# A change to a kernel

A Trainium2 kernel in raw Bass. Each change is traced through the code before it is run; then its result is given, and at the end why.

## The kernel

This version passes the check below. Parts that the changes do not touch are left out, as marked.

~~~python
from contextlib import ExitStack
import concourse.bass as bass
from concourse import mybir
F32 = mybir.dt.float32
F32R = mybir.dt.float32r
I32 = mybir.dt.int32
ALU = mybir.AluOpType
ACT = mybir.ActivationFunctionType
AXX = mybir.AxisListType.X
P = 128
EPS = 1e-5
LOG_EPS = 1e-8
# ... lines 13 to 15 left out
I, F, G, O = range(4)
def sync_names(nc, ctx, names):
    return {n: ctx.enter_context(nc.semaphore(n)) for n in names.split()}
def four_layers(nc, x_in, adj, adjT, Wg0, bg0, Wg1, bg1, WihT, WhhT, bihT, bhhT, WqkvT, Wo, W2, bias2,
                WlvT, a_col, WoutT, src_row, src_col, dst_row, dst_col, out):
    B = x_in.shape[0]
    T = C = P
    SKIPS = WihT.shape[1] // (4 * P)
    HEADS = a_col.shape[1]
    DH = C // HEADS
    E = src_row.shape[1]
    EC = E // P
    NB = 16
    TURNS = B // NB
    with ExitStack() as ctx:
        def sb(name, shape, dt=F32):
            return ctx.enter_context(nc.sbuf_tensor(name, shape, dt))
        passed = ctx.enter_context(nc.semaphore("passed"))
        def wait_apart(eng, sem, value):
            eng.wait_ge(sem, value)
            eng.sem_inc(passed, 1)
        def scope():
            stack = ctx.enter_context(ExitStack())
            return stack, lambda name, shape, dt=F32: stack.enter_context(nc.sbuf_tensor(name, shape, dt))
        x = sb("x", [P, B, C])
        ps = ctx.enter_context(nc.psum_tensor("ps", [P, 8, 512], F32))
        ident = sb("ident", [P, P])
        ones = sb("ones", [P, P])
        w_g = sb("w_g", [P, 2, P])
        cut0 = sb("cut0", [P, P])
        add1 = sb("add1", [P, P])
        b_lstm = sb("b_lstm", [P, SKIPS * 4])
        adjT_sb = sb("adjT_sb", [P, P])
        m_qk = sb("m_qk", [P, P])
        w_vo = sb("w_vo", [P, P])
        adj_causal = sb("adj_causal", [P, P])
        adj_ul = sb("adj_ul", [P, 2, P])
        diag_col = sb("diag_col", [P, 1])
        w2_hi = sb("w2_hi", [P, 3 * P], F32R)
        w2_lo = sb("w2_lo", [P, 3 * P], F32R)
        bias2_bc = sb("bias2_bc", [P, P])
# ... lines 57 to 63 stand in the diff
        hot_sd = sb("hot_sd", [P, E], F32R)
        hot_sT = sb("hot_sT", [P, EC, P])
        hot_dT = sb("hot_dT", [P, EC, P])
        same = sb("same", [P, EC, E])
        cut_f = sb("cut_f", [P, E])
        cut_b = sb("cut_b", [P, E])
        log_a = sb("log_a", [P, EC])
        half = sb("half", [P, NB])
        stats = sb("stats", [P, NB, 6])
        mv = sb("mv", [P, NB, 2])
        rstd = sb("rstd", [P, NB])
        shift = sb("shift", [P, NB])
        hn = sb("hn", [P, NB, C])
        def norm_stats(b0, k, n, done, slot=0):
            for j in range(k, k + n):
                nc.vector.bn_stats(stats[:, slot + j],
                                   x[:, bass.ds(b0 + j, 1), :].rearrange("p a c -> p (a c)")).then_inc(done, 1)
        def norm_aggr(k, n, done):
            for j in range(k, k + n):
                nc.vector.bn_aggr(mv[:, j], stats[:, j]).then_inc(done, 1)
        def norm_apply(b0, k, n, done, slot=0):
            for j in range(k, k + n):
                nc.vector.tensor_scalar(hn[:, slot + j], x[:, bass.ds(b0 + j, 1), :].rearrange("p a c -> p (a c)"),
                                        mv[:, slot + j, 0:1], rstd[:, slot + j:slot + j + 1], ALU.subtract,
                                        ALU.mult).then_inc(done, 1)
        GB = NB // 2
# ... lines 90 to 97 left out
        def make_rstd(pool, i, g):
            wait_apart(pool, sa(g, "a_aggr"), i * GB + GB)
            r = rstd[:, g * GB:(g + 1) * GB]
            nc.gpsimd.tensor_scalar(r, mv[:, g * GB:(g + 1) * GB, 1], EPS, None, ALU.add).then_inc(sa(g, "a_var"), 1)
            pool.wait_ge(sa(g, "a_var"), i + 1)
            nc.gpsimd.tensor_tensor(r, r, half[:, 0:GB], ALU.pow).then_inc(sa(g, "a_rstd"), 1)
            sh = shift[:, g * GB:(g + 1) * GB]
            nc.gpsimd.tensor_scalar(sh, mv[:, g * GB:(g + 1) * GB, 0], -1.0, None, ALU.mult).then_inc(
# ... lines 106 to 108 left out
            nc.gpsimd.tensor_tensor(sh, sh, r, ALU.mult).then_inc(sa(g, "a_shift"), 1)
        def relu_norm(act, i, g, k, n):
            if k == 0:
                act.wait_ge(sa(g, "a_shift"), i + 1)
            for j in range(g * GB + k, g * GB + k + n):
                nc.scalar.activation(hn[:, j], x[:, bass.ds(turn_start(i) + j, 1), :].rearrange("p a c -> p (a c)"),
                                     ACT.Relu, bias=shift[:, j:j + 1], scale=rstd[:, j:j + 1]).then_inc(
                                         sa(g, "a_hn"), 1)
# ... lines 117 to 119 left out
        part, tmp = scope()
# ... lines 121 to 132 left out
        a_sb = tmp("a_sb", [P, HEADS])
# ... lines 134 to 147 left out
        S = sync_names(nc, ctx, "ld_e ld_x0 ld_lstm ld_w ld_x1 ld_x pool_made dve_made w_high w_low pool_link dve_link "
                                "act_link pe_srt pe_w pe_b0 pe_adj")
        with nc.Block() as block:
            @block.sync
            def _(sp):
                ends = ((ends_row[:, 0], src_row.to_broadcast([P, E])), (ends_row[:, 1], dst_row.to_broadcast([P, E])),
                        (ends_col[:, 0], src_col), (ends_col[:, 1], dst_col))
                for dst, s in ends:
                    sp.dma_start(dst, s).then_inc(S["ld_e"], 16)
                sp.dma_start(x[:, 0:NB, :], x_in[0:NB].rearrange("b t c -> t b c")).then_inc(S["ld_x0"], 16)
                for dst, s in ((w_raw[:, 0], WihT), (w_raw[:, 1], WhhT), (b_ih[:], bihT), (b_hh[:], bhhT)):
                    sp.dma_start(dst, s).then_inc(S["ld_lstm"], 16)
                for dst, s in ((adj_sb[:], adj), (adjT_sb[:], adjT), (w_g[:, 0], Wg0), (w_g[:, 1], Wg1),
# ... lines 161 to 165 left out
                    sp.dma_start(dst, s).then_inc(S["ld_w"], 16)
# ... lines 167 to 174 left out
            def _(pool):
                n = [0]
                def link(ins):
                    n[0] += 1
                    ins.then_inc(S["pool_link"], 1)
                    pool.wait_ge(S["pool_link"], n[0])
# ... lines 181 to 184 left out
                nc.gpsimd.memset(ones[:], 1.0).then_inc(S["pool_made"], 1)
                link(nc.gpsimd.memset(ident[:], 0.0))
                link(nc.gpsimd.memset(half[:], -0.5))
                link(nc.gpsimd.affine_select(out=ident[:], in_=ident[:], compare_op=ALU.not_equal, fill=1.0, base=0,
# ... lines 189 to 192 left out
                link(nc.gpsimd.affine_select(out=adj_diag[:], in_=adjT_sb[:], compare_op=ALU.is_equal, fill=0.0,
                                             base=0, pattern=[[1, P]], channel_multiplier=-1))
                nc.gpsimd.memset(log_a[:], 0.0).then_inc(S["pool_made"], 1)
                pool.wait_ge(S["w_high"], 2)
                nc.gpsimd.tensor_tensor(lo_all[1], w_all[1], hi_all[1].bitcast(F32), ALU.subtract).then_inc(
                    S["w_low"], 1)
                link(nc.gpsimd.affine_select(out=adj_causal[:], in_=adj_sb[:], compare_op=ALU.is_ge, fill=NEG,
                                             base=0, pattern=[[-1, P]], channel_multiplier=1))
                link(nc.gpsimd.affine_select(out=adj_ul[:, 0], in_=adjT_sb[:], compare_op=ALU.is_gt, fill=0.0,
# ... lines 202 to 210 stand in the diff
                n = [0]
                def link(ins):
                    n[0] += 1
                    ins.then_inc(S["dve_link"], 1)
                    dve.wait_ge(S["dve_link"], n[0])
                dve.wait_ge(S["ld_e"], n_e)
                dve.wait_ge(S["pool_made"], 1)
                link(nc.vector.tensor_copy(ends_rowf[:], ends_row[:]))
                link(nc.vector.tensor_copy(ends_colf[:].rearrange("p c k -> p k c"), ends_col[:]))
                link(nc.vector.scalar_tensor_tensor(key_row[:], ends_rowf[:, 0], float(E), iota_e[:],
                                                    ALU.mult, ALU.add))
                link(nc.vector.scalar_tensor_tensor(key_col[:], ends_colf[:, :, 0], float(E), iota_p[:],
                                                    ALU.mult, ALU.add))
# ... lines 224 to 272 left out
                nc.vector.tensor_scalar(rank[:], rank[:], LOG_EPS, None, ALU.add).then_inc(S["dve_made"], 1)
# ... lines 274 to 276 left out
            def _(act):
# ... lines 278 to 280 left out
                for k in range(2):
                    nc.scalar.activation(hi_all[k], w_all[k], ACT.Copy).then_inc(S["w_high"], 1)
                act.wait_ge(S["ld_w"], n_w)
                nc.scalar.activation(lv_hi[:], w_lv[:], ACT.Copy).then_inc(S["w_high"], 1)
                nc.scalar.activation(w2_hi[:], w2_sb[:].rearrange("p k o -> p (k o)"), ACT.Copy).then_inc(S["w_high"], 1)
                act.wait_ge(S["dve_made"], 4)
                act.wait_ge(S["pool_made"], 2)
                nc.scalar.activation(log_a[:], rank[:], ACT.Ln).then_inc(S["act_link"], 1)
# ... lines 289 to 383 left out
        with nc.Block() as block:
# ... lines 385 to 397 left out
            def _(dve):
                def norm_piece(i, g, n):
                    if n in STATS_AT:
                        if (g, n) == (0, min(STATS_AT)):
                            dve.wait_ge(*(ld_x1 if isinstance(i, int) and i == 1 else ld_x))
# ... lines 403 to 406 left out
                def item(i, g, n, more, before):
                    if n == W0:
                        for c in range(CH):
                            dve.wait_ge(sa(g, "a_w0p"), i * CH + c + 1)
                            nc.vector.tensor_tensor(
                                hT[:, g, c * CB:(c + 1) * CB], ps[:, 4 * g + 2 + c].rearrange("p (b t) -> p b t", b=CB),
                                cut0[:].unsqueeze(1).to_broadcast([P, CB, T]), ALU.max).then_inc(sa(g, "a_w0"), 1)
                    elif n == U1:
                        for c in range(CH):
                            dve.wait_ge(sa(g, "a_up"), i * CH + c + 1)
                            nc.vector.tensor_tensor(
                                u[:, g, c * CB:(c + 1) * CB], ps[:, 4 * g + 2 + c].rearrange("p (b c) -> p b c", b=CB),
                                add1[:].unsqueeze(1).to_broadcast([P, CB, C]), ALU.add).then_inc(sa(g, "a_u"), 1)
# ... lines 420 to 428 left out
                    elif n == OUT and before:
                        for c in range(CH):
                            dve.wait_ge(sa(g, "a_outp"), i * CH - CH + c + 1)
                            xs = x[:, bass.ds(i * NB - NB + g * GB + c * CB, CB), :]
                            nc.vector.tensor_tensor(xs, xs, ps[:, 4 * g + 2 + c].rearrange("p (b c) -> p b c", b=CB),
                                                    ALU.add).then_inc(sa(g, "a_out"), 1)
                    elif n >= STEP:
# ... lines 436 to 441 left out
                        if j == 0:
                            nc.vector.tensor_tensor(cc, gi, gg, ALU.mult).then_inc(sa(g, "a_cell"), 1)
                        else:
                            nc.vector.tensor_tensor(gi, gi, gg, ALU.mult).then_inc(sa(g, "a_part"), 1)
                            dve.wait_ge(sa(g, "a_gate"), n0 + 3)
                            nc.vector.tensor_tensor(cc, cc, gf, ALU.mult).then_inc(sa(g, "a_part"), 1)
                            dve.wait_ge(sa(g, "a_part"), i * TP + parts_before[k] + 2)
                            nc.vector.tensor_tensor(cc, cc, gi, ALU.add).then_inc(sa(g, "a_cell"), 1)
# ... lines 450 to 453 left out
                        if k < NS - 1:
                            nc.vector.tensor_tensor(h_hi, go, tc, ALU.mult).then_inc(sa(g, "a_hid"), 1)
# ... lines 456 to 464 left out
            def _(act):
# ... lines 466 to 478 left out
                def gates(i, g, n, *_):
                    k = n - STEP
                    if k >= 0:
                        p, j, last, w0, w = steps[k]
                        for m, z in enumerate(gates_of[k]):
# ... lines 484 to 486 left out
                            nc.scalar.activation(gate[:, g, z, 0:w * GB], gate_bank(g, k, m)[:, 0:w * GB],
                                                 ACT.Tanh if z == G else ACT.Sigmoid,
                                                 bias=b_lstm[:, 4 * (p - 1) + z:4 * (p - 1) + z + 1]).then_inc(
# ... lines 490 to 502 left out
            def _(pe):
                def term(g, k, m, z, src, v_hi, v_lo, start, stop, half):
                    p, _, _, _, w = steps[k]
                    dst = gate_bank(g, k, m)[:, 0:w * GB]
# ... lines 507 to 519 left out
                def step(i, g, k):
                    p, j, last, w0, w = steps[k]
                    gates = list(enumerate(gates_of[k]))
                    if k == 0:
                        pe.wait_ge(sa(g, "a_Hlo"), i * CH + CH)
                    if j == 0:
                        v = (at(H_hi[:, g], p, j, w0, w), at(H_lo[:, g], p, j, w0, w))
                        src = 0
                    else:
                        v = (hid_hi[:, g, 0:w * GB], hid_lo[:, g, 0:w * GB])
                        src = 1
                    if k > 0 and not apart[k]:
                        pe.wait_ge(sa(g, "a_hid"), i * NS + k)
                    for m, z in gates[:2]:
                        if apart[k] and gates_before[k] + m >= 4:
                            pe.wait_ge(sa(g, "a_gate"), i * TG + gates_before[k] + m - 3)
                        term(g, k, m, z, src, *v, j == 0, True, 0)
                    if k > 0 and not apart[k]:
                        pe.wait_ge(lo_sem(g, k - 1), lo_count(i, k - 1))
                        if apart[k - 1]:
                            pe.wait_ge(lo_sem(g, k - 2), lo_count(i, k - 2))
                    for m, z in gates[:2]:
                        term(g, k, m, z, src, *v, j == 0, True, 1).then_inc(sa(g, "a_gatep"), 1)
                    for m, z in gates[2:]:
                        if apart[k]:
                            pe.wait_ge(sa(g, "a_gate"), i * TG + gates_before[k] + m - 3)
                        term(g, k, m, z, src, *v, j == 0, True, 0)
                        term(g, k, m, z, src, *v, j == 0, True, 1).then_inc(sa(g, "a_gatep"), 1)
# ... lines 548 to 591 left out
        part, tmp = scope()
        W1 = 4
        QB = NB // W1
# ... lines 595 to 602 left out
        S = sync_names(nc, ctx, "b_stats b_aggr b_var b_rstd b_hn b_hTp b_hT b_qp b_q b_vp b_v b_sp b_s b_max b_e b_pTp "
                                "b_pT b_op b_inv b_o")
# ... lines 605 to 626 left out
        def by4(ap, n=QB):
            return ap.rearrange("p (b t) -> p b t", b=n)
        def group_rstd(pool, s, count, g):
            r = rstd[:, g * QB:(g + 1) * QB]
            wait_apart(pool, s["aggr"], count * QB + QB)
            nc.gpsimd.tensor_scalar(r, mv[:, g * QB:(g + 1) * QB, 1], EPS, None, ALU.add).then_inc(s["var"], 1)
            pool.wait_ge(s["var"], count + 1)
            nc.gpsimd.tensor_tensor(r, r, half[:, 0:QB], ALU.pow).then_inc(s["rstd"], 1)
        NORM = {n: S["b_" + n] for n in ("stats", "aggr", "var", "rstd")}
        with nc.Block() as block:
# ... lines 637 to 643 left out
            def _(dve):
                def stage(i, what, g, more, before):
                    count = i * W1 + g + 1
                    if what == SCORE:
                        dve.wait_ge(S["b_sp"], count)
                        nc.vector.tensor_tensor(prob[:, g], by4(bank(SCORE, g)),
                                                adj_causal[:].unsqueeze(1).to_broadcast([P, QB, T]),
                                                ALU.add).then_inc(S["b_s"], 1)
# ... lines 652 to 676 left out
            def _(act):
                def copy(sem, count, dst, src, done, func=ACT.Copy):
                    act.wait_ge(sem, count)
                    nc.scalar.activation(dst, by4(src), func).then_inc(done, 1)
# ... lines 681 to 699 left out
            def _(pe):
# ... lines 701 to 704 left out
                def stage(i, what, g, more, before):
# ... lines 706 to 730 left out
                    elif what == OUT1:
# ... lines 732 to 735 left out
                        four(bank(OUT1, g), lambda dst, b: nc.tensor.matmul(dst, probT[:, g, b], val[:, g, b],
# ... lines 737 to 739 left out
        part, tmp = scope()
        hT2_hi = tmp("hT2_hi", [P, 2, QB, T], F32R)
        hT2_lo = tmp("hT2_lo", [P, 2, QB, T], F32R)
        hw = tmp("hw", [P, 2, 2, QB, C])
        xb = tmp("xb", [P, NB, C])
        S = sync_names(nc, ctx, "c_stats c_aggr c_var c_rstd c_nmean c_shift c_hn c_hTp c_hTh c_hTl c_wp c_hw c_xb "
                                "c_own c_op c_o")
# ... lines 747 to 753 stand in the diff
                def stage(i, what, g, more, before):
                    count = i * W1 + g
                    if what == XB:
                        if before:
                            pool.wait_ge(S["c_o"], count - W1 + 1)
                        nc.gpsimd.tensor_tensor(xb[:, g * QB:(g + 1) * QB], x[:, bass.ds(i * NB + g * QB, QB), :],
                                                bias2_bc[:].unsqueeze(1).to_broadcast([P, QB, C]),
                                                ALU.add).then_inc(S["c_xb"], 1)
                    elif what == SCALE2 and more:
                        of = slice(g * QB, (g + 1) * QB)
                        r, sh = rstd[:, of], shift[:, of]
# ... lines 765 to 767 left out
                        nc.gpsimd.tensor_scalar(r, mv[:, of, 1], EPS, None, ALU.add).then_inc(S["c_var"], 1)
                        nc.gpsimd.tensor_scalar(sh, mv[:, of, 0], -1.0, None, ALU.mult).then_inc(S["c_nmean"], 1)
                        pool.wait_ge(S["c_var"], count + 1)
                        nc.gpsimd.tensor_tensor(r, r, half[:, 0:QB], ALU.pow).then_inc(S["c_rstd"], 1)
                        pool.wait_ge(S["c_nmean"], count + 1)
                        pool.wait_ge(S["c_rstd"], count + 1)
                        nc.gpsimd.tensor_tensor(sh, sh, r, ALU.mult).then_inc(S["c_shift"], 1)
                pipeline(pool, stage, IN_TURN)
            @block.vector
            def _(dve):
                def stage(i, what, g, more, before):
                    count = i * W1 + g
                    if what == HT2:
                        dve.wait_ge(S["c_hTh"], count + 1)
                        nc.vector.scalar_tensor_tensor(hT2_lo[:, g % 2], by4(bank2(HT2, g)), 0.0,
                                                       hT2_hi[:, g % 2].bitcast(F32),
                                                       ALU.max, ALU.subtract).then_inc(S["c_hTl"], 1)
                    elif what == OWN:
# ... lines 786 to 792 stand in the diff
                        dve.wait_ge(S["c_op"], count + 1)
                        nc.vector.tensor_tensor(x[:, bass.ds(i * NB + g * QB, QB), :], by4(bank2(OUT2, g)),
                                                xb[:, g * QB:(g + 1) * QB], ALU.add).then_inc(S["c_o"], 1)
                    elif what == STATS2 and more:
                        norm_stats((i + 1) * NB + g * QB, 0, QB, S["c_stats"], g * QB)
                        wait_apart(dve, S["c_stats"], count * QB + QB)
                        if before:
                            wait_apart(dve, S["c_shift"], count - W1 + 1)
                        norm_aggr(g * QB, QB, S["c_aggr"])
                pipeline(dve, stage, IN_TURN)
            @block.scalar
            def _(act):
                def stage(i, what, g, more, before):
                    count = i * W1 + g
                    if what == HT2:
                        act.wait_ge(S["c_hTp"], count + 1)
                        nc.scalar.activation(hT2_hi[:, g % 2], by4(bank2(HT2, g)), ACT.Relu).then_inc(S["c_hTh"], 1)
                    elif what == MIX:
                        act.wait_ge(S["c_wp"], count + 1)
# ... lines 812 to 818 stand in the diff
                        act.wait_ge(S["c_shift"], count + 1)
                        for j in range(g * QB, (g + 1) * QB):
                            nc.scalar.activation(hn[:, j],
                                                 x[:, bass.ds((i + 1) * NB + j, 1), :].rearrange("p a c -> p (a c)"),
                                                 ACT.Relu, bias=shift[:, j:j + 1],
                                                 scale=rstd[:, j:j + 1]).then_inc(S["c_hn"], 1)
                pipeline(act, stage, IN_TURN)
            @block.tensor
            def _(pe):
                def stage(i, what, g, more, before):
                    count = i * W1 + g
                    if what == HT2:
                        if before:
                            pe.wait_ge(S["c_hn"], (count - W1 + 1) * QB)
                        if before or g > 1:
                            pe.wait_ge(S["c_hTl"], count - 1)
                        for b in range(QB):
                            ins = nc.tensor.transpose(bank2(HT2, g)[:, b * T:(b + 1) * T], hn[:, g * QB + b], ident[:])
                        ins.then_inc(S["c_hTp"], 1)
                    elif what == MIX:
# ... lines 839 to 853 stand in the diff
                        if before or g > 1:
                            pe.wait_ge(S["c_o"], count - 1)
                        for k in range(2):
                            ins = nc.tensor.matmul(bank2(OUT2, g), adj_ul[:, k],
                                                   hw[:, g % 2, k].rearrange("p b o -> p (b o)"),
                                                   start=(k == 0), stop=(k == 1))
                        ins.then_inc(S["c_op"], 1)
                pipeline(pe, stage, IN_TURN)
        part.close()
        part, tmp = scope()
        NG = B // QB
        HB = QB // 2
# ... lines 866 to 1022 stand in the diff
                        nc.tensor.matmul(dst, hT_hi[:, b], lv_hi[:], start=True, stop=False)
# ... lines 1024 to 1033 stand in the diff
                        for b in range(2):
                            dst = ps[:, 3 + k, b * E:(b + 1) * E]
# ... lines 1036 to 1045 stand in the diff
        ex = tmp("ex", [P, EC, B * HEADS])
        att = tmp("att", [P, EC, B * HEADS])
        xv_hi = tmp("xv_hi", [P, QB * C], F32R)
# ... lines 1049 to 1055 stand in the diff
            def _(sp):
                with sp.Fori(0, NG) as n:
                    sp.wait_ge(S["e_o"], n + 1)
                    sp.dma_start(out[bass.ds(n * QB, QB)].rearrange("b t c -> t b c"),
                                 x[:, bass.ds(n * QB, QB), :]).then_inc(S["e_st"], 16)
                sp.wait_ge(S["e_st"], 16 * NG)
            @block.gpsimd
            def _(pool):
                def low_values(n):
                    pool.wait_ge(S["e_xvh"], n + 1)
                    nc.gpsimd.tensor_tensor(xv_lo[:], xv[:, bass.ds(n * QB, QB), :].rearrange("p b c -> p (b c)"),
                                            xv_hi[:].bitcast(F32), ALU.subtract).then_inc(S["e_xvl"], 1)
                with pool.Fori(0, NG) as n:
                    low_values(n)
# ... lines 1070 to 1077 stand in the diff
                                                 ALU.max).then_inc(S["e_fb"], 1)
                    dve.wait_ge(S["e_fb"], 2 * s + 2)
# ... lines 1080 to 1088 stand in the diff
                    nc.vector.reciprocal(att[:, :, cols], ps[:, 2:2 + EC, cols]).then_inc(S["e_inv"], 1)
                    dve.wait_ge(S["e_inv"], n + 1)
                    nc.vector.tensor_tensor(att[:, :, cols], att[:, :, cols], ex[:, :, cols], ALU.mult).then_inc(
                        S["e_att"], 1)
                def weigh(n):
                    dve.wait_ge(S["e_att"], n + 1)
                    for k in range(2):
                        for c in range(EC):
                            if k == 0:
                                dve.wait_ge(S["e_vp"], n * EC + c + 1)
                            nc.vector.tensor_tensor(
                                va[:, c, k * HB:(k + 1) * HB].rearrange("p b (h d) -> p (b h) d", h=HEADS),
                                ps[:, c, k * HB * C:(k + 1) * HB * C].rearrange("p (n d) -> p n d", d=DH),
                                att[:, c, bass.ds(n * GH + k * HB * HEADS, HB * HEADS)].unsqueeze(2).to_broadcast(
                                    [P, HB * HEADS, DH]),
                                ALU.mult).then_inc(S["e_va"], 1)
                def finish(n):
                    xs = x[:, bass.ds(n * QB, QB), :]
                    dve.wait_ge(S["e_op"], n + 1)
                    nc.vector.tensor_tensor(xs, xs, by4(ps[:, 7]), ALU.add).then_inc(S["e_o"], 1)
# ... lines 1109 to 1116 left out
            def _(act):
                def high_values(n, before):
                    if before:
                        act.wait_ge(S["e_vp"], n * EC)
                        act.wait_ge(S["e_xvl"], n)
                    nc.scalar.activation(xv_hi[:], xv[:, bass.ds(n * QB, QB), :].rearrange("p b c -> p (b c)"),
                                         ACT.Copy).then_inc(S["e_xvh"], 1)
                def copy_y(n):
                    act.wait_ge(S["e_yp"], n + 1)
                    nc.scalar.activation(y3[:], by4(ps[:, 6]), ACT.Copy).then_inc(S["e_y"], 1)
                high_values(0, False)
                for s in range(BH):
                    act.wait_ge(S["e_sub"], s + 1)
                    nc.scalar.activation(expT[:, s], bwd[:, s], ACT.Exp).then_inc(S["e_exp"], 1)
                high_values(1, True)
                with act.Fori(0, NG - 2) as n:
                    copy_y(n)
                    high_values(n + 2, True)
                copy_y(NG - 2)
                copy_y(NG - 1)
# ... lines 1137 to 1153 stand in the diff
                                               start=(k == 0), stop=(k == EC - 1))
                ins.then_inc(S["e_denp"], 1)
                def values(n):
                    pe.wait_ge(S["e_xvh"], n + 1)
                    pe.wait_ge(S["e_xvl"], n + 1)
                    for c in range(EC):
                        nc.tensor.matmul(ps[:, c], hot_d[:, c * P:(c + 1) * P], xv_hi[:], start=True, stop=False)
                        nc.tensor.matmul(ps[:, c], hot_d[:, c * P:(c + 1) * P], xv_lo[:], start=False,
                                         stop=True).then_inc(S["e_vp"], 1)
                def aggregate(n):
                    for b in range(QB):
                        if b % HB == 0:
                            pe.wait_ge(S["e_va"], (2 * n + b // HB + 1) * EC)
# ... lines 1167 to 1220 left out
~~~

## The check

Each version is built for the chip and then run in the instruction-level simulator with its race detector on. The run must end, and the outputs must be finite and agree with the reference within bounds. A version can fail by a data race, a semaphore race, a deadlock, NaN or inf, wrong values, a read of memory that it has not written, or a refusal by the build. The simulator fills memory that was never written with NaN and refuses most reads of bytes that still belong to an earlier tile. The race detector takes semaphore waits and drains, with what follows from them, as order. Queue order serves between TensorE's matmuls and transposes, except in the row-tile case below; on another engine it does not order a compute instruction's write after an earlier compute instruction's read, whatever the distance. It also counts as data races, when nothing orders them, two engines on one PSUM bank and 32-partition quadrant, reads included; two matmuls from different row tiles of one tiling mode into one bank and quadrant; and two Pool instructions in which different Q7 cores both read or both write the same 16 partitions, the cores being counted from each operand's start partition. A wait on an engine's compute instruction covers its earlier compute instructions. Most reads of SBUF or PSUM bytes last written under another tensor's name are refused, padding included.

## Change 1, to the kernel above

~~~diff
--- before.py
+++ after.py
@@ -57,7 +57,8 @@
         lv_hi = sb("lv_hi", [P, 2 * P], F32R)
         lv_lo = sb("lv_lo", [P, 2 * P], F32R)
         w_out = sb("w_out", [P, P])
-        a_blk = sb("a_blk", [P, HEADS])
+        a_wide = sb("a_wide", [P, 32 + 28])
+        a_blk = a_wide[:, 28:28 + HEADS]
         iota_p = sb("iota_p", [P, EC])
         hot_s = sb("hot_s", [P, E])
         hot_d = sb("hot_d", [P, E], F32R)
@@ -202,9 +203,10 @@
                                              base=0, pattern=[[-1, P]], channel_multiplier=1))
                 link(nc.gpsimd.affine_select(out=adj_ul[:, 1], in_=adjT_sb[:], compare_op=ALU.is_gt, fill=0.0,
                                              base=0, pattern=[[1, P]], channel_multiplier=-1))
-                link(nc.gpsimd.affine_select(out=a_blk[:], in_=a_sb[:], compare_op=ALU.is_ge, fill=0.0,
+                link(nc.gpsimd.memset(a_wide[:], 0.0))
+                link(nc.gpsimd.affine_select(out=a_blk, in_=a_sb[:], compare_op=ALU.is_ge, fill=0.0,
                                              base=0, pattern=[[-DH, HEADS]], channel_multiplier=1))
-                link(nc.gpsimd.affine_select(out=a_blk[:], in_=a_blk[:], compare_op=ALU.is_ge, fill=0.0,
+                link(nc.gpsimd.affine_select(out=a_blk, in_=a_blk, compare_op=ALU.is_ge, fill=0.0,
                                              base=DH - 1, pattern=[[DH, HEADS]], channel_multiplier=-1))
             @block.vector
             def _(dve):
@@ -747,7 +749,7 @@
         HT2, MIX, OUT2, OWN, STATS2, SCALE2, APPLY2, XB = range(8)
         IN_TURN = [(HT2, 0), (XB, 0), (MIX, 1), (OWN, 1), (OUT2, 2), (STATS2, 0), (SCALE2, 0), (APPLY2, 1)]
         def bank2(what, g):
-            return ps[:, {HT2: 0, OWN: 2, OUT2: 6}[what] + g % 2]
+            return ps[:, {HT2: 0, OUT2: 6}[what] + g % 2]
         with nc.Block() as block:
             @block.gpsimd
             def _(pool):
@@ -786,7 +788,7 @@
                         own = xb[:, g * QB:(g + 1) * QB]
                         dve.wait_ge(S["c_xb"], count + 1)
                         dve.wait_ge(S["c_wp"], count + 1)
-                        nc.vector.scalar_tensor_tensor(own, by4(bank2(OWN, g)), diag_col[:], own,
+                        nc.vector.scalar_tensor_tensor(own, ps[:, 2:6, 0:C], diag_col[:], own,
                                                        ALU.mult, ALU.add).then_inc(S["c_own"], 1)
                     elif what == OUT2:
                         dve.wait_ge(S["c_own"], count + 1)
@@ -812,7 +814,7 @@
                         if before or g > 1:
                             act.wait_ge(S["c_op"], count - 1)
                         nc.scalar.activation(hw[:, g % 2].rearrange("p k b o -> p b k o"),
-                                             ps[:, 4:6].rearrange("p a (b k o) -> p (a b) k o", b=2, k=2),
+                                             ps[:, 2:6, C:3 * C].rearrange("p b (k o) -> p b k o", k=2),
                                              ACT.Copy).then_inc(S["c_hw"], 1)
                     elif what == APPLY2 and more:
                         act.wait_ge(S["c_hTp"], count + 1)
@@ -839,15 +841,12 @@
                         pe.wait_ge(S["c_hTl"], count + 1)
                         if before or g > 0:
                             pe.wait_ge(S["c_hw"], count)
-                        if before or g > 1:
-                            pe.wait_ge(S["c_own"], count - 1)
+                            pe.wait_ge(S["c_own"], count)
                         for b in range(QB):
-                            mix = ps[:, 4 + b // 2, (b % 2) * 2 * C:(b % 2 + 1) * 2 * C]
-                            own = bank2(OWN, g)[:, b * C:(b + 1) * C]
-                            for dst, of in ((mix, slice(C, 3 * C)), (own, slice(0, C))):
-                                nc.tensor.matmul(dst, hT2_hi[:, g % 2, b], w2_hi[:, of], start=True, stop=False)
-                                nc.tensor.matmul(dst, hT2_hi[:, g % 2, b], w2_lo[:, of], start=False, stop=False)
-                                ins = nc.tensor.matmul(dst, hT2_lo[:, g % 2, b], w2_hi[:, of], start=False, stop=True)
+                            dst = ps[:, 2 + b, 0:3 * C]
+                            nc.tensor.matmul(dst, hT2_hi[:, g % 2, b], w2_hi[:], start=True, stop=False)
+                            nc.tensor.matmul(dst, hT2_hi[:, g % 2, b], w2_lo[:], start=False, stop=False)
+                            ins = nc.tensor.matmul(dst, hT2_lo[:, g % 2, b], w2_hi[:], start=False, stop=True)
                         ins.then_inc(S["c_wp"], 1)
                     elif what == OUT2:
                         pe.wait_ge(S["c_hw"], count + 1)
@@ -866,157 +865,134 @@
         NV = 1
         GH = QB * HEADS
         BH = B * HEADS // P
+        SET = P // HEADS
+        PER = SET // QB
         xv = tmp("xv", [P, B, C])
-        lg = tmp("lg", [P, EC, B * HEADS])
+        log_bc = tmp("log_bc", [P, E])
         edges, edge = scope()
+        log_diag = edge("log_diag", [P, EC, P])
         hT_hi = edge("hT_hi", [P, QB, T], F32R)
         hT_lo = edge("hT_lo", [P, QB, T], F32R)
         rl = edge("rl", [P, 2, 512])
         xq_hi = edge("xq_hi", [P, QB, C], F32R)
         xq_lo = edge("xq_lo", [P, QB, C], F32R)
         lr = edge("lr", [P, QB, E])
-        S = sync_names(nc, ctx, "d_stats d_aggr d_var d_rstd d_nmean d_shift d_hns d_hnv d_hTp d_hTh d_hTl d_xp d_xqh d_xql "
-                                "d_xv d_zp d_rl d_lr d_lgp d_lg")
+        S = sync_names(nc, ctx, "d_stats d_aggr d_var d_rstd d_nmean d_shift d_hn d_hTp d_hTh d_hTl d_xp d_xqh d_xql "
+                                "d_xv d_zp d_rl d_lr d_lgp d_logd d_logp d_log")
         def part_of_x(k):
             return ps[:, 1:3].rearrange("p a (b k c) -> p a b k c", b=2, k=2)[:, :, :, k]
         def by22(buf):
             return buf[:].rearrange("p (a b) c -> p a b c", a=2)
+        def slots(n):
+            return slice(n % 4 * QB, n % 4 * QB + QB)
+        def logit_rows(k):
+            return ps[:, 5 + k % 3, k // 3 * E:k // 3 * E + E]
         with nc.Block() as block:
-            def steps_of(engine, step):
-                step(0, False, 3)
-                step(1, True, 3)
-                with engine.Fori(2, NG - 3) as n:
-                    step(n, True, 3)
-                for n in range(NG - 3, NG):
-                    step(n, True, NG - 1 - n)
             @block.gpsimd
             def _(pool):
-                def scale_and_shift(n, before):
-                    wait_apart(pool, S["d_aggr"], n * QB + QB)
-                    if before:
-                        wait_apart(pool, S["d_hns"], n * (QB - NV))
-                        wait_apart(pool, S["d_hnv"], n * NV)
-                    nc.gpsimd.tensor_scalar(rstd[:, 0:QB], mv[:, 0:QB, 1], EPS, None, ALU.add).then_inc(S["d_var"], 1)
-                    nc.gpsimd.tensor_scalar(shift[:, 0:QB], mv[:, 0:QB, 0], -1.0, None, ALU.mult).then_inc(
-                        S["d_nmean"], 1)
+                for n in range(NG):
+                    r, sh = rstd[:, slots(n)], shift[:, slots(n)]
+                    pool.wait_ge(S["d_aggr"], n * QB + QB)
+                    nc.gpsimd.tensor_scalar(r, mv[:, slots(n), 1], EPS, None, ALU.add).then_inc(S["d_var"], 1)
+                    nc.gpsimd.tensor_scalar(sh, mv[:, slots(n), 0], -1.0, None, ALU.mult).then_inc(S["d_nmean"], 1)
                     pool.wait_ge(S["d_var"], n + 1)
-                    nc.gpsimd.tensor_tensor(rstd[:, 0:QB], rstd[:, 0:QB], half[:, 0:QB], ALU.pow).then_inc(
-                        S["d_rstd"], 1)
+                    nc.gpsimd.tensor_tensor(r, r, half[:, 0:QB], ALU.pow).then_inc(S["d_rstd"], 1)
                     pool.wait_ge(S["d_nmean"], n + 1)
                     pool.wait_ge(S["d_rstd"], n + 1)
-                    nc.gpsimd.tensor_tensor(shift[:, 0:QB], shift[:, 0:QB], rstd[:, 0:QB], ALU.mult).then_inc(
-                        S["d_shift"], 1)
-                scale_and_shift(0, False)
-                with pool.Fori(1, NG) as n:
-                    scale_and_shift(n, True)
+                    nc.gpsimd.tensor_tensor(sh, sh, r, ALU.mult).then_inc(S["d_shift"], 1)
+                    pool.wait_ge(S["d_shift"], n + 1)
+                    if n >= 4:
+                        pool.wait_ge(S["d_hTp"], n - 3)
+                    for b in range(QB):
+                        j = n % 4 * QB + b
+                        nc.gpsimd.tensor_scalar(hn[:, j], x[:, n * QB + b], rstd[:, j:j + 1], shift[:, j:j + 1],
+                                                ALU.mult, ALU.add).then_inc(S["d_hn"], 1)
             @block.vector
             def _(dve):
-                def norm_sums(n, before=True, between=None):
-                    norm_stats(n * QB, 0, QB, S["d_stats"])
-                    if between:
-                        between()
-                    wait_apart(dve, S["d_stats"], n * QB + QB)
-                    if before:
-                        wait_apart(dve, S["d_shift"], n)
-                    norm_aggr(0, QB, S["d_aggr"])
-                def normalise(n, before=True):
-                    dve.wait_ge(S["d_shift"], n + 1)
-                    if before:
-                        dve.wait_ge(S["d_hTp"], n)
-                    for j in range(NV):
-                        nc.vector.tensor_scalar(hn[:, j], x[:, bass.ds(n * QB + j, 1), :].rearrange("p a c -> p (a c)"),
-                                                rstd[:, j:j + 1], shift[:, j:j + 1], ALU.mult, ALU.add).then_inc(
-                                                    S["d_hnv"], 1)
+                def norm_sums(n):
+                    if n >= 4:
+                        dve.wait_ge(S["d_shift"], n - 3)
+                    for b in range(QB):
+                        nc.vector.bn_stats(stats[:, n % 4 * QB + b], x[:, n * QB + b]).then_inc(S["d_stats"], 1)
+                    dve.wait_ge(S["d_stats"], n * QB + QB)
+                    for b in range(QB):
+                        nc.vector.bn_aggr(mv[:, n % 4 * QB + b], stats[:, n % 4 * QB + b]).then_inc(S["d_aggr"], 1)
                 def low_hT(n):
                     dve.wait_ge(S["d_hTh"], n + 1)
                     nc.vector.scalar_tensor_tensor(hT_lo[:], by4(ps[:, 0]), 0.0, hT_hi[:].bitcast(F32),
                                                    ALU.max, ALU.subtract).then_inc(S["d_hTl"], 1)
-                def step(n, before, more):
+                for n in range(3):
+                    norm_sums(n)
+                for c in range(EC):
+                    nc.vector.tensor_scalar(log_diag[:, c], ident[:], log_a[:, c:c + 1], None, ALU.mult).then_inc(
+                        S["d_logd"], 1)
+                low_hT(0)
+                dve.wait_ge(S["d_logp"], 1)
+                nc.vector.tensor_copy(log_bc[:], ps[:, 7, 0:E]).then_inc(S["d_log"], 1)
+                for n in range(NG):
                     dve.wait_ge(S["d_xqh"], n + 1)
                     nc.vector.tensor_tensor(by22(xq_lo), part_of_x(0), by22(xq_hi).bitcast(F32),
                                             ALU.subtract).then_inc(S["d_xql"], 1)
-                    if more > 0:
+                    if n + 1 < NG:
                         low_hT(n + 1)
-                    if more > 1:
-                        normalise(n + 2)
-                    if more == 3:
-                        norm_sums(n + 3, between=(lambda: add_log(n - 1)) if before else None)
-                    elif before:
-                        add_log(n - 1)
+                    if n + 3 < NG:
+                        norm_sums(n + 3)
                     for k in range(2):
                         dve.wait_ge(S["d_rl"], n * 2 + k + 1)
+                        if k == 0 and n > 0:
+                            dve.wait_ge(S["d_lgp"], n)
                         nc.vector.scalar_tensor_tensor(
                             lr[:, 2 * k:2 * k + 2].rearrange("p b e -> p (b e)"), ps[:, 3 + k], SLOPE, rl[:, k],
                             ALU.mult, ALU.add).then_inc(S["d_lr"], 1)
-                def add_log(n):
-                    dve.wait_ge(S["d_lgp"], n + 1)
-                    nc.vector.tensor_tensor(lg[:, :, bass.ds(n * GH, GH)],
-                                            ps[:, 5, 0:EC * GH].rearrange("p (c m) -> p c m", c=EC),
-                                            log_a[:].unsqueeze(2).to_broadcast([P, EC, GH]), ALU.add).then_inc(
-                                                S["d_lg"], 1)
-                norm_sums(0, before=False)
-                normalise(0, False)
-                norm_sums(1)
-                low_hT(0)
-                normalise(1)
-                norm_sums(2)
-                steps_of(dve, step)
-                add_log(NG - 1)
             @block.scalar
             def _(act):
-                def relu_norm(n, before=True):
-                    act.wait_ge(S["d_shift"], n + 1)
-                    if before:
-                        act.wait_ge(S["d_hTp"], n)
-                    for j in range(NV, QB):
-                        nc.scalar.activation(hn[:, j], x[:, bass.ds(n * QB + j, 1), :].rearrange("p a c -> p (a c)"),
-                                             ACT.Relu, bias=shift[:, j:j + 1], scale=rstd[:, j:j + 1]).then_inc(
-                                                 S["d_hns"], 1)
                 def high_hT(n):
                     act.wait_ge(S["d_hTp"], n + 1)
+                    if n > 0:
+                        act.wait_ge(S["d_xp"], n)
                     nc.scalar.activation(hT_hi[:], by4(ps[:, 0]), ACT.Relu).then_inc(S["d_hTh"], 1)
-                def step(n, before, more):
+                high_hT(0)
+                for n in range(NG):
                     act.wait_ge(S["d_xp"], n + 1)
+                    if n > 0:
+                        act.wait_ge(S["d_zp"], n * 2)
                     nc.scalar.activation(by22(xq_hi), part_of_x(0), ACT.Copy).then_inc(S["d_xqh"], 1)
-                    if more > 0:
+                    if n + 1 < NG:
                         high_hT(n + 1)
-                    if more > 1:
-                        relu_norm(n + 2)
                     act.wait_ge(S["d_xql"], n + 1)
-                    nc.scalar.activation(xv[:, bass.ds(n * QB, QB), :].rearrange("p (k b) c -> p k b c", k=2),
+                    nc.scalar.activation(xv[:, n * QB:n * QB + QB].rearrange("p (k b) c -> p k b c", k=2),
                                          part_of_x(1), ACT.Copy).then_inc(S["d_xv"], 1)
                     for k in range(2):
                         act.wait_ge(S["d_zp"], n * 2 + k + 1)
-                        if k == 0 and before:
-                            act.wait_ge(S["d_lr"], n * 2)
+                        if n > 0:
+                            act.wait_ge(S["d_lr"], n * 2 - 1 + k)
                         nc.scalar.activation(rl[:, k], ps[:, 3 + k], ACT.Relu, scale=1.0 - SLOPE).then_inc(
                             S["d_rl"], 1)
-                relu_norm(0, False)
-                high_hT(0)
-                relu_norm(1)
-                steps_of(act, step)
             @block.tensor
             def _(pe):
                 def transpose(n):
-                    pe.wait_ge(S["d_hnv"], (n + 1) * NV)
-                    pe.wait_ge(S["d_hns"], (n + 1) * (QB - NV))
+                    pe.wait_ge(S["d_hn"], n * QB + QB)
+                    if n > 0:
+                        pe.wait_ge(S["d_hTl"], n)
                     for b in range(QB):
-                        ins = nc.tensor.transpose(ps[:, 0, b * T:(b + 1) * T], hn[:, b], ident[:])
+                        ins = nc.tensor.transpose(ps[:, 0, b * T:(b + 1) * T], hn[:, n % 4 * QB + b], ident[:])
                     ins.then_inc(S["d_hTp"], 1)
-                def logits(n, before=True):
-                    if before:
-                        pe.wait_ge(S["d_lg"], n)
+                def logits(n):
+                    slot, rows = n % PER, logit_rows(n // PER)
                     pe.wait_ge(S["d_lr"], n * 2 + 2)
                     for b in range(QB):
-                        for c in range(EC):
-                            col = c * GH + b * HEADS
-                            ins = nc.tensor.matmul(ps[:, 5, col:col + HEADS], lr[:, b, c * P:(c + 1) * P], a_blk[:],
-                                                   start=True, stop=True)
+                        ins = nc.tensor.matmul(rows[b * 32:b * 32 + 32], a_wide[:, 28 - HEADS * slot:60 - HEADS * slot],
+                                               lr[:, b], start=(slot == 0), stop=(slot == PER - 1))
                     ins.then_inc(S["d_lgp"], 1)
-                def step(n, before, more):
+                transpose(0)
+                pe.wait_ge(S["d_logd"], EC)
+                for c in range(EC):
+                    ins = nc.tensor.matmul(ps[:, 7, c * P:(c + 1) * P], ones[:], log_diag[:, c], start=True, stop=True)
+                ins.then_inc(S["d_logp"], 1)
+                for n in range(NG):
                     pe.wait_ge(S["d_hTh"], n + 1)
                     pe.wait_ge(S["d_hTl"], n + 1)
-                    if before:
+                    if n > 0:
                         pe.wait_ge(S["d_xv"], n)
                     for b in range(QB):
                         dst = ps[:, 1 + b // 2, (b % 2) * 2 * C:(b % 2 + 1) * 2 * C]
@@ -1024,10 +1000,10 @@
                         nc.tensor.matmul(dst, hT_hi[:, b], lv_lo[:], start=False, stop=False)
                         ins = nc.tensor.matmul(dst, hT_lo[:, b], lv_hi[:], start=False, stop=True)
                     ins.then_inc(S["d_xp"], 1)
-                    if more > 0:
+                    if n + 1 < NG:
                         transpose(n + 1)
-                    if before:
-                        logits(n - 1, not (isinstance(n, int) and n == 1))
+                    if n > 0:
+                        logits(n - 1)
                     pe.wait_ge(S["d_xqh"], n + 1)
                     pe.wait_ge(S["d_xql"], n + 1)
                     for k in range(2):
@@ -1036,10 +1012,11 @@
                             nc.tensor.matmul(dst, xq_hi[:, 2 * k + b], hot_sd[:], start=True, stop=False)
                             ins = nc.tensor.matmul(dst, xq_lo[:, 2 * k + b], hot_sd[:], start=False, stop=True)
                         ins.then_inc(S["d_zp"], 1)
-                transpose(0)
-                steps_of(pe, step)
+                    if n == 0:
+                        pe.wait_ge(S["d_log"], 1)
                 logits(NG - 1)
         edges.close()
+        lgs = tmp("lgs", [P, BH, E])
         fwd = tmp("fwd", [P, BH, E])
         bwd = tmp("bwd", [P, BH, E])
         expT = tmp("expT", [P, BH, E])
@@ -1049,7 +1026,7 @@
         xv_lo = tmp("xv_lo", [P, QB * C], F32R)
         va = tmp("va", [P, EC, QB, C])
         y3 = tmp("y3", [P, QB, T])
-        S = sync_names(nc, ctx, "e_lgTp e_fb e_m e_sub e_exp e_exTp e_ex e_denp e_inv e_att e_xvh e_xvl e_vp e_va "
+        S = sync_names(nc, ctx, "e_lg e_fb e_m e_sub e_exp e_exTp e_ex e_denp e_inv e_att e_xvh e_xvl e_vp e_va "
                                 "e_yp e_y e_op e_o e_st")
         with nc.Block() as block:
             @block.sync
@@ -1070,8 +1047,9 @@
             @block.vector
             def _(dve):
                 for s in range(BH):
-                    src = ps[:, s, 0:E]
-                    dve.wait_ge(S["e_lgTp"], s + 1)
+                    src = lgs[:, s]
+                    nc.vector.tensor_tensor(src, logit_rows(s), log_bc[:], ALU.add).then_inc(S["e_lg"], 1)
+                    dve.wait_ge(S["e_lg"], s + 1)
                     nc.vector.tensor_tensor_scan(fwd[:, s], cut_f[:], src, 0.0, ALU.add, ALU.max).then_inc(
                         S["e_fb"], 1)
                     nc.vector.tensor_tensor_scan(bwd[:, s, ::-1], cut_b[:, ::-1], src[:, ::-1], 0.0, ALU.add,
@@ -1080,9 +1058,13 @@
                     nc.vector.tensor_tensor(fwd[:, s], fwd[:, s], bwd[:, s], ALU.max).then_inc(S["e_m"], 1)
                     dve.wait_ge(S["e_m"], s + 1)
                     nc.vector.tensor_tensor(bwd[:, s], src, fwd[:, s], ALU.subtract).then_inc(S["e_sub"], 1)
+                dve.wait_ge(S["e_exTp"], BH)
                 for c in range(EC):
-                    dve.wait_ge(S["e_exTp"], BH)
-                    nc.vector.tensor_copy(ex[:, c], ps[:, 4 + c]).then_inc(S["e_ex"], 1)
+                    for s in range(BH):
+                        rows = slice(s * P, (s + 1) * P)
+                        nc.vector.tensor_copy(ex[:, c, rows].rearrange("p (k q h) -> p k q h", k=PER, q=QB),
+                                              ps[:, c, rows].rearrange("p (q k h) -> p k q h", k=PER, q=QB)).then_inc(
+                                                  S["e_ex"], 1)
                 dve.wait_ge(S["e_denp"], 1)
                 def attention(n):
                     cols = bass.ds(n * GH, GH)
@@ -1137,17 +1119,12 @@
             @block.tensor
             def _(pe):
                 for s in range(BH):
-                    for c in range(EC):
-                        ins = nc.tensor.transpose(ps[:, s, c * P:(c + 1) * P],
-                                                  lg[:, c, s * P:(s + 1) * P], ident[:])
-                    ins.then_inc(S["e_lgTp"], 1)
-                for s in range(BH):
                     pe.wait_ge(S["e_exp"], s + 1)
                     for c in range(EC):
-                        ins = nc.tensor.transpose(ps[:, 4 + c, s * P:(s + 1) * P], expT[:, s, c * P:(c + 1) * P],
+                        ins = nc.tensor.transpose(ps[:, c, s * P:(s + 1) * P], expT[:, s, c * P:(c + 1) * P],
                                                   ident[:])
                     ins.then_inc(S["e_exTp"], 1)
-                pe.wait_ge(S["e_ex"], EC)
+                pe.wait_ge(S["e_ex"], EC * BH)
                 for c in range(EC):
                     for k in range(EC):
                         ins = nc.tensor.matmul(ps[:, 2 + c], same[:, k, c * P:(c + 1) * P], ex[:, k],
~~~

### Trace

1. Hunks in order.
- Setup: `a_blk` becomes a view, columns 28 to 28+HEADS, of the new `a_wide` [P, 60].
- Pool setup: a linked memset of `a_wide`, then the two `affine_select` calls on the view.
- `bank2`: the OWN entry goes; HT2 (banks 0, 1) and OUT2 (banks 6, 7) stay.
- DVE OWN: reads `ps[:, 2:6, 0:C]` in place of bank 2 or 3.
- ACT MIX: reads `ps[:, 2:6, C:3 * C]` in place of banks 4 and 5.
- PE MIX: one 384-column group per b in bank 2+b; waits `c_hw` and `c_own` up to count.
- Phase d: loops unrolled; logits accumulate transposed in banks 5 to 7; Pool normalises; `log_bc` is made through bank 7; `lg` goes.
- Phase e: `lgs` is added on DVE; the first transposes go; `exT` moves to banks 0 and up; `ex` is copied with a reorder; the `e_ex` count becomes EC * BH.

2. `a_wide`. Do the zero columns exist before the logits read them? `link(nc.gpsimd.memset(a_wide[:], 0.0))` waits for its own completion on `pool_link`, and each `affine_select` is linked as well. The padding is therefore written under the name `a_wide`, and the view is written after it. The slice `28 - HEADS * slot:60 - HEADS * slot` is always 32 wide; with HEADS = 4, slot 7 gives 0:32 and slot 0 gives 28:60, both inside 60 columns. HEADS itself comes from an input shape that is not printed, but the constant 28 fits 4, and then SET = 32 and PER = 8.

3. PE MIX in phase c. QB = 16 // 4 = 4, so b = 0..3 uses banks 2, 3, 4, 5, columns 0 to 383. A group of 384 fp32 columns fits one 2 KiB bank, and `start=True` occurs once per bank per group, so no second open group loses its bits. The banks are now single-buffered: MIX of count 1 waits `c_hw` >= 1 and `c_own` >= 1, both readers of count 0. A middle trip, count 6, waits for 6 and 6. The write-after-read side closes there.

4. Readers of those banks. After `ins.then_inc(S["c_wp"], 1)` for count 0, which waits do the two readers make? DVE OWN: `dve.wait_ge(S["c_xb"], count + 1)`, `dve.wait_ge(S["c_wp"], count + 1)`, then the `scalar_tensor_tensor` that reads `ps[:, 2:6, 0:C]` over all 128 partitions. ACT MIX: `act.wait_ge(S["c_wp"], count + 1)`, from g = 2 on `act.wait_ge(S["c_op"], count - 1)`, then the activation that reads `ps[:, 2:6, C:3 * C]` over all 128 partitions. The columns are disjoint, but the banks 2 to 5 and the four quadrants are the same. The Trainium skill's page "PSUM — Partial Sum Buffer" says that a ScalarE read and a VectorE read in one bank and quadrant collide, disjoint columns included. The check counts this as a data race.

5. Is there an indirect order between OWN(count) and the ACT read of MIX(count)? For DVE to follow ACT, some semaphore DVE has waited on must depend on `c_hw` >= count + 1 or on a later ACT increment. At count 0, DVE in that turn has done HT2 of count 1, which waits `c_hTh` >= 2. ACT raises that in its HT2 stage, which stands before MIX in `IN_TURN`, so it covers nothing of MIX(0). `c_xb` comes from Pool, whose XB stage waits on `c_o` of the preceding turn of four groups. `c_op` for this group does depend on `c_hw`, through PE's `pe.wait_ge(S["c_hw"], count + 1)` in OUT2, but DVE waits for that only in its OUT2 stage, which has lag 2 and follows OWN.

6. The opposite direction: does ACT follow DVE? ACT waits `c_wp` >= count + 1, and PE's MIX waited `c_own` >= count, which covers OWN of earlier groups only. At count 2, `c_op` >= 1 covers OUT2 of count 0. Neither reaches OWN(2). At the last group the same values stand with larger numbers. So the pair is unordered in every group. Both engines are released by one increment of `c_wp`, which makes a real overlap likely, besides being unordered. In the removed code DVE read bank 2 or 3 and ACT read banks 4 and 5, so no bank was common.

7. Could the build stop first? OWN takes one PSUM tensor input, `ps[:, 2:6, 0:C]` as [P, 4, 128], against `own` [P, 4, 128] in SBUF; ACT reads [P, 4, 2, 128] into a view of `hw` with the matching order. In phase d the Pool operands `hn`, `x`, `rstd`, `shift` are all SBUF. The logits outputs start at partitions 0, 32, 64 and 96, which the page "TensorE: Matmul & The Clock Gate" gives as the column tile positions. The operands are fp32 as before. SBUF growth is small: `lg` goes, `lgs`, `log_bc` and `log_diag` come; no total can be formed from the printed lines.

8. Phase d logits. Slot 0 starts a group, slot 7 stops it, in one bank and quadrant b. With k = n // 8, k = 0, 1, 2 take banks 5, 6, 7, and k = 3 takes bank 5 at column E. The group of k = 3 begins after k = 0 has ended, so cleared bits hurt nothing. Bank 7 first holds the log sums; `pe.wait_ge(S["d_log"], 1)` at n = 0 stands before any logits. Row = b*32 + slot*4 + h, and the copy `(q k h)` to `(k q h)` puts it at n*GH + b*HEADS + h, as `attention` expects.

9. Phase d buffers. Does `hT_hi` get overwritten early? ACT waits `d_xp` >= n. `hT_lo` at n+1 follows `d_hTh`, which follows that same wait. `xq_hi` waits `d_zp` >= 2n; `rl[:, k]` waits `d_lr` >= 2n - 1 + k, which is 1 for n = 1, k = 0, so the half is free. `lr` waits `d_lgp` >= n. For deadlock, n = 0: PE issues xp, transpose(1), then z; DVE does `xql`, `low_hT(1)`, `norm_sums(3)`; Pool runs ahead to n = 3 without needing DVE beyond `d_aggr`. No cycle appears.

10. Phase e: DVE reads `logit_rows(s)` in banks 5 to 7 while PE writes banks 0 and up after `e_exp`; the PE values wait is `e_ex` >= EC * BH, and DVE raises exactly EC * BH. These close.

11. Weighing. Building looks possible, and nothing earlier in the setup fails. The first fault met is in phase c: DVE OWN and ACT MIX reading PSUM banks 2 to 5 with no wait between them, from the first group on and on every schedule. The forecast is a data race, a PSUM bank conflict between the two reads.

Verdict before the run: it fails with a data race (chance of passing: 4 in 100).

### Result

The version failed with a data race.

~~~text
PsumBankConflict: PSUM bank conflict (core 0): Activation READ(ps) and the earlier DVE READ(ps) both use PSUM bank 2, partitions 0-31, and nothing orders them: the earlier instruction is DVE instruction #1831 and engine Activation is only synchronized with DVE instructions through #1821.
Prior Instruction I-5861 : DVE TensorScalarPtr wait:S[c_wp]>=1 out=[dt.float32@xb_set:[[2048, 128], [1, 512]]] in=[dt.float32@ps_set+1024:[[4096, 128], [512, 4], [1, 128]], dt.float32@diag_col_set:[[1, 128], [1, 1]], dt.float32@xb_set:[[2048, 128], [1, 512]]] op0=AluOpType.mult reverse0=False op1=AluOpType.add reverse1=False apply_transpose=False is_tensor_scalar_addr=False is_scalar_tensor_tensor=True is_tensor_tensor_scan=False negate_second_output=False  update:S[c_own]++1
Current Instruction I-6247 : ACT Activation wait:S[c_wp]>=1 out=[dt.float32@hw_set:[[2048, 128], [128, 4], [512, 2], [1, 128]]] in=[dt.float32@ps_set+1152:[[4096, 128], [512, 4], [1, 256]], 0, 1, 0] func=ActivationFunctionType.Copy  update:S[c_hw]++1
~~~

## Trying a fix

Step 4 found this fault. The DVE read at `ps_set+1024` is OWN(0), #1831, and the Activation read at `ps_set+1152` is MIX(0). Both wait only `c_wp` >= 1, share bank 2, and ACT is synchronized with DVE only through #1821. A wait by OWN on `c_hw` must order them.

~~~diff
--- before.py
+++ after.py
@@ -789,4 +789,5 @@
                         dve.wait_ge(S["c_xb"], count + 1)
                         dve.wait_ge(S["c_wp"], count + 1)
+                        dve.wait_ge(S["c_hw"], count + 1)
                         nc.vector.scalar_tensor_tensor(own, ps[:, 2:6, 0:C], diag_col[:], own,
                                                        ALU.mult, ALU.add).then_inc(S["c_own"], 1)
~~~

OWN(count) now follows the ACT copy of the same group, and PE's wait on `c_own` keeps the next copy behind OWN. No cycle appears: ACT MIX(count) needs `c_wp` and an older `c_op`, neither of which needs OWN(count). Uncounted `c_hw` increments come after that same `c_own` wait. The printed waits of phases d and e seem to close, but neither phase has been reached yet, and left-out lines may hide a second fault. A pass is likely. Chance of passing: 80 in 100.

The patched version passed the check.

The run confirms that OWN's new wait on `c_hw` removes the race and adds no deadlock; the patched version was not run on a chip. It cures the fault by putting OWN after the ACT copy of the same group; later DVE instructions stand behind the same wait. "Both wait only `c_wp` >= 1" is false of OWN: it also has `dve.wait_ge(S["c_xb"], count + 1)`, which does not order OWN(0) against MIX(0). No other place to mend shows in the printed lines.

## Why change 1 failed

The deciding rule is the one that the PSUM page states and the check applies: ScalarE and VectorE may not touch one bank and quadrant without an order between them, reads and disjoint columns included. Before the change no such order was needed, because `bank2(OWN, g)` and `ps[:, 4:6]` never shared a bank. On a chip the fault is real wherever the two reads overlap in time: the page reports `PSUM_COLLISION` and mostly wrong data for the colliding readers.

The trace in hindsight. The forecast was right. Step 4 decided it, by setting the two `c_wp` waits beside the four shared banks; steps 5 and 6 closed both directions of order.

Step 10 is false in one phrase: "the PE values wait is `e_ex` >= EC * BH". That wait stands before the denominator matmuls on `same`; `values` waits `e_xvh` and `e_xvl`. The count itself, EC × BH, is right.

Steps 2 and 8 took HEADS = 4, slot 7 and k = 3 from unprinted shapes, and step 5 used the lags of a `pipeline` body left out. The patched version keeps phases d and e unchanged and passed, which settles the doubts of steps 7 to 10 for the check.

To carry over. When a change packs the outputs of several matmuls into shared PSUM banks, list which engines read each bank after the common increment; a ScalarE and a VectorE reader of one bank and quadrant need an order between them, even at disjoint columns.
